# A change to a kernel

A Trainium2 kernel in Tile for eight cores. Each change is traced through the code before it is run; then its result is given, and at the end why.

## The inputs

From the reference program:

~~~python
kernel_name = 'mk_seq_preln_d1_jaxref_r4_3f6865'
~~~

The reference program's inputs, by name, type and shape, before any split over the cores:

~~~text
L0_attn_x: bfloat16 [8, 1024, 256]
L0_attn_Wq: bfloat16 [256, 256]
L0_attn_bq: bfloat16 [256]
L0_attn_Wk: bfloat16 [256, 256]
L0_attn_bk: bfloat16 [256]
L0_attn_Wv: bfloat16 [256, 256]
L0_attn_bv: bfloat16 [256]
L0_attn_Wo: bfloat16 [256, 256]
L0_attn_bo: bfloat16 [256]
L0_attn_dp_w1: bfloat16 [256, 128]
L0_attn_dp_b1: bfloat16 [128]
L0_attn_ln_g: bfloat16 [128]
L0_attn_ln_b: bfloat16 [128]
L0_attn_dp_w2: bfloat16 [128, 1]
L0_attn_dp_b2: bfloat16 [1]
L0_attn_g_w1: bfloat16 [1, 16]
L0_attn_g_b1: bfloat16 [16]
L0_attn_g_w2: bfloat16 [16, 1]
L0_attn_g_b2: bfloat16 [1]
L0_ffn_gate_w: bfloat16 [8, 256]
L0_ffn_gate_bias: bfloat16 [8]
L0_ffn_w1: bfloat16 [8, 128, 256]
L0_ffn_w2: bfloat16 [8, 256, 128]
L0_ffn_w3: bfloat16 [8, 128, 256]
L0_ffn_shared_gate_w: bfloat16 [256, 256]
L0_ffn_shared_up_w: bfloat16 [256, 256]
L0_ffn_shared_down_w: bfloat16 [256, 256]
~~~

## The kernel

This version passes the check below.

~~~python
import concourse.bass as bass
import concourse.tile as tile
from concourse import mybir
from concourse.kernels.custom_comms.mesh import tile_mesh_allgather_device
from concourse.masks import make_identity
BF = mybir.dt.bfloat16
HF = mybir.dt.float16
F32 = mybir.dt.float32
ACTF = mybir.ActivationFunctionType
ALU = mybir.AluOpType
AX = mybir.AxisListType
S = 1024
E = 256
NB = 8
H = 16
EPS = 1e-5
SHIFT = 24.0
RC_MIN = 1e-30
RC_MAX = 1e25
GROUPS = [list(range(8))]
def input_shard_spec():
    w = ("core_a", "core_b", "hbm")
    return {
        "L0_attn_x": (w, None, None),
        "L0_ffn_w1": (w, None, None),
        "L0_ffn_w2": (w, None, None),
        "L0_ffn_w3": (w, None, None),
        "L0_ffn_shared_gate_w": (w, None),
        "L0_ffn_shared_up_w": (w, None),
        "L0_ffn_shared_down_w": (w, None),
    }
CHUNKS = [(0, 2), (2, 2), (4, 2), (6, 1), (7, 1)]
LAG = 2
def kernel(tc, ins, outs):
    nc = tc.nc
    out = outs[0]
    a = {k[len("L0_attn_"):]: v[:] for k, v in ins.items() if k.startswith("L0_attn_")}
    f = {k[len("L0_ffn_"):]: v[:] for k, v in ins.items() if k.startswith("L0_ffn_")}
    V, G, A, T = nc.vector, nc.gpsimd, nc.scalar, nc.tensor
    with (
        tc.sbuf_pool(name="const", bufs=1) as cp,
        tc.sbuf_pool(name="big", bufs=1) as bp,
        tc.sbuf_pool(name="work", bufs=2) as wp,
        tc.sbuf_pool(name="pp", bufs=18) as ppool,
        tc.tile_pool(name="dr", bufs=2, space=bass.MemoryType.DRAM) as drp,
        tc.psum_pool(name="ps_s", bufs=2) as ps_s,
        tc.psum_pool(name="ps_o", bufs=1) as ps_o,
        tc.psum_pool(name="ps_f", bufs=2) as ps_f,
        tc.psum_pool(name="ps_a", bufs=1) as ps_a,
    ):
        def pf(shape, dt=F32):
            return ps_f.tile(shape, dt, name="pf", tag="pf")
        def pa(shape, dt=F32):
            return ps_a.tile(shape, dt, name="pa", tag="pa")
        x_sb = bp.tile([128, NB, E], BF, name="x_sb")
        xr = a["x"][0].rearrange("(b p) e -> p b e", p=128)
        def load(eng, name, shape, src):
            t = cp.tile(shape, BF, name=name)
            eng.dma_start(out=t[:], in_=src)
            return t
        def bcast(eng, name, n, src):
            t = cp.tile([128, n], BF, name=name)
            eng.dma_start(out=t[:], in_=src.partition_broadcast(128))
            return t
        SY, AC = nc.sync, nc.scalar
        SY.dma_start(out=x_sb[:, 0:2, :], in_=xr[:, 0:2, :])
        wk = load(AC, "wk", [128, 2, E], a["Wk"].rearrange("(k p) d -> p k d", p=128))
        bk = load(SY, "bk", [128, 2], a["bk"].rearrange("(c p) -> p c", p=128))
        wq = load(SY, "wq", [128, 2, E], a["Wq"].rearrange("(k p) d -> p k d", p=128))
        AC.dma_start(out=x_sb[:, 2:8, :], in_=xr[:, 2:8, :])
        bq = load(SY, "bq", [128, 2], a["bq"].rearrange("(c p) -> p c", p=128))
        wvh = cp.tile([128, 2, 384], BF, name="wvh")
        AC.dma_start(out=wvh[:, :, 256:384], in_=a["dp_w1"].rearrange("(k p) d -> p k d", p=128))
        SY.dma_start(out=wvh[:, :, 0:256], in_=a["Wv"].rearrange("(k p) d -> p k d", p=128))
        bvh = cp.tile([128, 384], BF, name="bvh")
        AC.dma_start(out=bvh[:, 256:384], in_=a["dp_b1"].partition_broadcast(128))
        SY.dma_start(out=bvh[:, 0:256], in_=a["bv"].partition_broadcast(128))
        w1n = load(SY, "w1n", [128, E], f["w1"][0])
        w3n = load(SY, "w3n", [128, E], f["w3"][0])
        w2n = load(SY, "w2n", [128, 2, 128], f["w2"][0].rearrange("(j p) f -> p j f", p=128))
        shn = cp.tile([96, E], BF, name="shn")
        for i, n_ in enumerate(("shared_gate_w", "shared_up_w", "shared_down_w")):
            SY.dma_start(out=shn[32 * i:32 * i + 32, :], in_=f[n_])
        gv = cp.tile([128, 3], BF, name="gv")
        SY.dma_start(out=gv[:, 0:1], in_=a["ln_g"].rearrange("(p o) -> p o", o=1))
        SY.dma_start(out=gv[:, 1:2], in_=a["ln_b"].rearrange("(p o) -> p o", o=1))
        SY.dma_start(out=gv[:, 2:3], in_=a["dp_w2"])
        dpb2 = bcast(SY, "dpb2", 1, a["dp_b2"])
        gw1 = bcast(SY, "gw1", 16, a["g_w1"].rearrange("o h -> (o h)"))
        gb1 = bcast(SY, "gb1", 16, a["g_b1"])
        gw2 = bcast(SY, "gw2", 16, a["g_w2"].rearrange("h o -> (h o)"))
        gb2 = bcast(SY, "gb2", 1, a["g_b2"])
        wo = load(SY, "wo", [128, 2, E], a["Wo"].rearrange("(k p) d -> p k d", p=128))
        bo = load(SY, "bo", [1, E], a["bo"].rearrange("(o e) -> o e", o=1))
        gbias = bcast(SY, "gbias", 8, f["gate_bias"])
        gwn = load(SY, "gwn", [8, E], f["gate_w"])
        mhalf = cp.tile([128, 8], F32, name="mhalf")
        ident = cp.tile([128, 128], BF, name="ident")
        identh = cp.tile([128, 128], HF, name="identh")
        nshift = cp.tile([128, 1], F32, name="nshift")
        hm8 = cp.tile([128, 8], HF, name="hm8")
        hm = cp.tile([128, 8, 256], HF, name="hm")
        ones = cp.tile([1, 128], BF, name="ones")
        bkf = cp.tile([128, 2], F32, name="bkf")
        gvf = cp.tile([128, 2], F32, name="gvf")
        def consts():
            G.memset(mhalf[:], -0.5)
            G.memset(nshift[:], -SHIFT)
            G.memset(ones[:], 1.0)
            G.memset(hm8[:], 1.0)
            G.affine_select(out=hm8[:], in_=hm8[:], pattern=[[-16, 8]], compare_op=ALU.is_ge, fill=0.0, base=0, channel_multiplier=1)
            G.affine_select(out=hm8[:], in_=hm8[:], pattern=[[16, 8]], compare_op=ALU.is_ge, fill=0.0, base=15, channel_multiplier=-1)
            make_identity(nc, ident[:])
            V.tensor_copy(identh[:], ident[:])
        def rstd_of(var, n, name):
            r = wp.tile([128, n], F32, name=name, bufs=4)
            ve = wp.tile([128, n], F32, name=name + "e")
            V.tensor_scalar(ve[:], var, EPS, None, ALU.add)
            G.tensor_tensor(r[:], ve[:], mhalf[:, 0:n], ALU.pow)
            return r
        xnT = bp.tile([128, 2, S], HF, name="xnT")
        kT = bp.tile([128, 2, S], HF, name="kT")
        qm = [bp.tile([128, 8, S], HF, name=f"qm{c}") for c in range(2)]
        def ln_stats(u0, nu):
            nb = 2 * nu
            mv = wp.tile([128, nb, 2], F32, name=f"mv{nu}", bufs=4)
            sts = []
            for bi in range(nb):
                st = wp.tile([128, 6], F32, name="st", bufs=6)
                V.bn_stats(out=st[:], in_=x_sb[:, 2 * u0 + bi, :])
                sts.append(st)
            for bi in range(nb):
                V.bn_aggr(out=mv[:, bi, :], in_=sts[bi][:])
            return mv, rstd_of(mv[:, :, 1], nb, f"rs{nu}")
        def ln_norm(u, mv, rs, i0):
            xn = wp.tile([128, 2, E], HF, name="xn", bufs=3)
            for bi in range(2):
                i = i0 + bi
                V.tensor_scalar(xn[:, bi, :], x_sb[:, 2 * u + bi, :], mv[:, i, 0:1], rs[:, i:i + 1], ALU.subtract, ALU.mult)
            pt = pf([128, 2, 256], HF)
            for j in range(2):
                for bi in range(2):
                    T.transpose(pt[:, j, bi * 128:(bi + 1) * 128], xn[:, bi, j * 128:(j + 1) * 128], identh[:])
            return pt
        def ln_evict(u, pt, on_act):
            dst = xnT[:, :, u * 256:(u + 1) * 256]
            if on_act:
                A.copy(dst, pt[:])
            else:
                V.tensor_copy(dst, pt[:])
        def qk_mm(u, w):
            p = pf([128, 2, 256], F32)
            for c in range(2):
                for k in range(2):
                    T.matmul(p[:, c, :], w[:, k, c * 128:(c + 1) * 128], xnT[:, k, u * 256:(u + 1) * 256], start=(k == 0), stop=(k == 1))
            return p
        def k_evict(u, p):
            for c in range(2):
                A.activation(kT[:, c, u * 256:(u + 1) * 256], p[:, c, :], ACTF.Identity, bias=bkf[:, c:c + 1])
        def q_evict(u, p):
            q = wp.tile([128, 2, 256], HF, name="q", bufs=3)
            V.tensor_tensor(q[:], p[:], bq[:, :, None].to_broadcast([128, 2, 256]), ALU.add)
            return q
        def q_mask(u, q, c, eng):
            eng.tensor_tensor(qm[c][:, :, u * 256:(u + 1) * 256], q[:, c, None, :].to_broadcast([128, 8, 256]), hm[:], ALU.mult)
        vp = bp.tile([128, NB, H, 17], HF, name="vp")
        gate = bp.tile([128, NB], F32, name="gate")
        hv = bp.tile([128, NB, 384], HF, name="hv")
        mvh = bp.tile([128, NB, 2], F32, name="mvh")
        def vh_block(b):
            p = pf([128, 384], F32)
            for k in range(2):
                T.matmul(p[:], xnT[:, k, b * 128:(b + 1) * 128], wvh[:, k, :], start=(k == 0), stop=(k == 1))
            V.tensor_tensor(hv[:, b, :], p[:], bvh[:], ALU.add)
        def h_stats(b):
            st = wp.tile([128, 6], F32, name="sth", bufs=4)
            V.bn_stats(out=st[:], in_=hv[:, b, 256:384])
            V.bn_aggr(out=mvh[:, b, :], in_=st[:])
        def gate_a():
            return rstd_of(mvh[:, :, 1], 8, "rh")
        def gate_b(r):
            V.tensor_copy(gvf[:], gv[:, 0:2])
            pt = pa([128, NB, 128], HF)
            for b in range(NB):
                hn = wp.tile([128, 128], HF, name="hn", bufs=3)
                V.tensor_scalar(hn[:], hv[:, b, 256:384], mvh[:, b, 0:1], r[:, b:b + 1], ALU.subtract, ALU.mult)
                T.transpose(pt[:, b, :], hn[:], identh[:])
            hg = wp.tile([128, NB, 128], HF, name="hg", bufs=1)
            A.activation(hg[:], pt[:], ACTF.Gelu, scale=gvf[:, 0:1], bias=gvf[:, 1:2])
            return hg
        def gate_c(hg):
            pd = pa([128, NB], F32)
            for b in range(NB):
                T.matmul(pd[:, b:b + 1], hg[:, b, :], gv[:, 2:3], start=True, stop=True)
            dr = wp.tile([128, NB], F32, name="dr", bufs=1)
            V.tensor_scalar(dr[:], pd[:], dpb2[:, 0:1], None, ALU.add)
            g1 = wp.tile([128, NB, 16], F32, name="g1", bufs=1)
            V.tensor_tensor(g1[:], dr[:, :, None].to_broadcast([128, NB, 16]), gw1[:, None, :].to_broadcast([128, NB, 16]), ALU.mult)
            V.tensor_tensor(g1[:], g1[:], gb1[:, None, :].to_broadcast([128, NB, 16]), ALU.add)
            g2 = wp.tile([128, NB, 16], F32, name="g2", bufs=1)
            A.activation(g2[:], g1[:], ACTF.Gelu)
            V.tensor_tensor(g2[:], g2[:], gw2[:, None, :].to_broadcast([128, NB, 16]), ALU.mult)
            g3 = wp.tile([128, NB], F32, name="g3", bufs=1)
            V.tensor_reduce(g3[:], g2[:], AX.X, ALU.add)
            V.tensor_scalar(g3[:], g3[:], gb2[:, 0:1], None, ALU.add)
            A.activation(gate[:], g3[:], ACTF.Tanh)
            for b in range(NB):
                V.tensor_scalar(vp[:, b, :, 0:16], hv[:, b, 0:256].rearrange("p (h d) -> p h d", d=16), gate[:, b:b + 1], None, ALU.mult)
        wmine = bp.tile([128, 960], BF, name="wmine")
        wall = bp.tile([128, 8, 960], BF, name="wall")
        gwT = bp.tile([128, 2, 8], BF, name="gwT")
        thr8 = cp.tile([128, 8, 8], F32, name="thr8")
        sel = cp.tile([8, 8, 128], HF, name="sel")
        def late_consts():
            G.memset(thr8[:], 0.0)
            G.affine_select(out=thr8[:], in_=thr8[:], pattern=[[-1, 8], [1, 8]], compare_op=ALU.is_ge, fill=-1e-37, base=0, channel_multiplier=0)
            G.memset(sel[:], 1.0)
            G.affine_select(out=sel[:], in_=sel[:], pattern=[[-1, 8], [0, 128]], compare_op=ALU.is_equal, fill=0.0, base=0, channel_multiplier=1)
        wsh = bp.tile([128, 2, 2, 256], BF, name="wsh")
        def weight_prep():
            p = pa([128, 960], BF)
            for i, s_ in enumerate([w1n[:, 0:128], w1n[:, 128:256], w3n[:, 0:128], w3n[:, 128:256], w2n[:, 0, :], w2n[:, 1, :]]):
                T.transpose(p[:, i * 128:(i + 1) * 128], s_, ident[:])
            for j in range(2):
                T.transpose(p[:, 768 + j * 96:768 + (j + 1) * 96], shn[:, j * 128:(j + 1) * 128], ident[0:96, 0:96])
            return p
        def weight_send():
            tile_mesh_allgather_device(tc, wall[:], wmine[:], "R p f -> S p R f", replica_groups=GROUPS)
        def weight_tail():
            for j in range(2):
                for i in range(2):
                    o = 768 + j * 96 + i * 32
                    V.tensor_copy(wsh[:, i, j, :].rearrange("p (r f) -> p r f", f=32), wall[:, :, o:o + 32])
            p2 = pa([128, 2, 8], BF)
            for j in range(2):
                T.transpose(p2[:, j, :], gwn[:, j * 128:(j + 1) * 128], ident[0:8, 0:8])
            V.tensor_copy(gwT[:], p2[:])
        def up_w(e, which, j):
            if e < 8:
                o = which * 256 + j * 128
                return wall[:, e, o:o + 128]
            k = e - 8
            return wsh[:, which, j, k * 128:(k + 1) * 128]
        def down_w(e):
            if e < 8:
                return wall[:, e, 512:768]
            o = 768 + (e - 8) * 96 + 64
            return wall[:, :, o:o + 32]
        x2 = bp.tile([128, NB, E], F32, name="x2")
        oT = bp.tile([128, 2, S], HF, name="oT")
        fin = bp.tile([128, NB, E], BF, name="fin")
        def tiles_of(ci):
            qb0, nqb = CHUNKS[ci]
            for c in range(2):
                kbs = list(range(qb0 + nqb))
                if nqb == 1:
                    kbs = [qb0] + kbs[:-1]
                for kb in kbs:
                    skip = max(0, kb - qb0)
                    w = (nqb - skip) * 128
                    per = 1024 // w
                    for h0 in range(0, 8, per):
                        yield (ci, c, kb, skip, w, list(range(h0, h0 + per)))
        def qk_exp(t):
            ci, c, kb, skip, w, hs = t
            qb0, nqb = CHUNKS[ci]
            qs = (qb0 + skip) * 128
            n = len(hs)
            s = ps_s.tile([128, n, w], F32, name="s", tag="s")
            per = 512 // w
            for h0 in range(0, n, per):
                T.matmul(s[:, h0:h0 + per, :], kT[:, c, kb * 128:(kb + 1) * 128],
                         qm[c][:, hs[h0]:hs[h0] + per, qs:qs + w], start=True, stop=True)
            p = ppool.tile([128, n, w], BF, name="p", tag="p")
            A.activation(p[:], s[:], ACTF.Exp, bias=nshift[:], scale=0.25)
            if kb >= qb0:
                G.affine_select(out=p[:, :, 0:128], in_=p[:, :, 0:128], pattern=[[0, n], [1, 128]],
                                compare_op=ALU.is_ge, fill=0.0, base=0, channel_multiplier=-1)
            return p
        rcall = bp.tile([128, NB, H], F32, name="rcall")
        def normalise(ci, c, ob):
            qb0, nqb = CHUNKS[ci]
            rc = rcall[:, qb0:qb0 + nqb, c * 8:(c + 1) * 8]
            V.reciprocal(rc, ob[:, :, :, 16])
            on = wp.tile([128, nqb, 8, 16], HF, name="on")
            V.tensor_tensor(on[:], ob[:, :, :, 0:16], rc[:, :, :, None].to_broadcast([128, nqb, 8, 16]), ALU.mult)
            pt = pa([128, nqb * 128], HF)
            for qb in range(nqb):
                T.transpose(pt[:, qb * 128:(qb + 1) * 128], on[:, qb].rearrange("p h d -> p (h d)"), identh[:])
            V.tensor_copy(oT[:, c, qb0 * 128:(qb0 + nqb) * 128], pt[:])
        obs = {}
        def pv(t, p):
            ci, c, kb, skip, w, hs = t
            qb0, nqb = CHUNKS[ci]
            first = (ci, c) not in obs
            if first:
                obs[(ci, c)] = ps_o.tile([128, nqb, 8, 17], F32, name="ob", tag="ob")
            ob = obs[(ci, c)]
            for hi, h in enumerate(hs):
                for qi in range(nqb - skip):
                    qb = qi + skip
                    T.matmul(ob[:, qb, h, :], p[:, hi, qi * 128:(qi + 1) * 128], vp[:, kb, c * 8 + h, :],
                             start=first, stop=(kb == (qb0 - 1 if nqb == 1 else qb0 + qb)), skip_group_check=True)
                    first = False
            if kb == (qb0 - 1 if nqb == 1 else qb0 + nqb - 1) and hs[-1] == 7:
                normalise(ci, c, ob)
                return c == 1
            return False
        def post(ci):
            qb0, nqb = CHUNKS[ci]
            n = nqb * 128
            tail = ci == len(CHUNKS) - 1
            mv = wp.tile([128, nqb, 2], F32, name="mv2")
            for qb in range(nqb):
                b = qb0 + qb
                p = pf([128, E], F32) if tail else pa([128, E], F32)
                T.matmul(p[:], ones[:], bo[:], start=True, stop=False)
                for c in range(2):
                    T.matmul(p[:], oT[:, c, b * 128:(b + 1) * 128], wo[:, c, :], start=False, stop=(c == 1))
                V.tensor_tensor(x2[:, b, :], p[:], x_sb[:, b, :], ALU.add)
                st = wp.tile([128, 6], F32, name="st2", bufs=4)
                V.bn_stats(out=st[:], in_=x2[:, b, :])
                V.bn_aggr(out=mv[:, qb, :], in_=st[:])
                yield
            rs = rstd_of(mv[:, :, 1], nqb, "rs2")
            yn = wp.tile([128, nqb, E], HF, name="yn")
            for qb in range(nqb):
                V.tensor_scalar(yn[:, qb, :], x2[:, qb0 + qb, :], mv[:, qb, 0:1], rs[:, qb:qb + 1], ALU.subtract, ALU.mult)
            pt = pa([128, 2, n], HF)
            for j in range(2):
                for qb in range(nqb):
                    T.transpose(pt[:, j, qb * 128:(qb + 1) * 128], yn[:, qb, j * 128:(j + 1) * 128], identh[:])
            yT = wp.tile([128, 2, n], HF, name="yT")
            V.tensor_copy(yT[:], pt[:])
            yield
            pl = pa([128, nqb, 8], F32)
            for qb in range(nqb):
                for j in range(2):
                    T.matmul(pl[:, qb, :], yT[:, j, qb * 128:(qb + 1) * 128], gwT[:, j, :], start=(j == 0), stop=(j == 1))
            sg = wp.tile([128, nqb, 8], F32, name="sg")
            A.activation(sg[:], pl[:], ACTF.Tanh, scale=0.5)
            V.tensor_scalar(sg[:], sg[:], 0.5, 0.5, ALU.mult, ALU.add)
            sc = wp.tile([128, nqb, 8], F32, name="sc")
            V.tensor_tensor(sc[:], sg[:], gbias[:, None, :].to_broadcast([128, nqb, 8]), ALU.add)
            sc4 = sc[:].rearrange("p b (g k) -> p b g k", k=2)
            gs = wp.tile([128, nqb, 4], F32, name="gs")
            V.tensor_tensor(gs[:], sc4[:, :, :, 0], sc4[:, :, :, 1], ALU.add)
            def rank(v, m, nm):
                d = wp.tile([128, nqb, m, m], F32, name=nm + "d")
                V.tensor_tensor(d[:], v[:, :, None, :].to_broadcast([128, nqb, m, m]), v[:, :, :, None].to_broadcast([128, nqb, m, m]), ALU.subtract)
                V.tensor_tensor(d[:], d[:], thr8[:, None, 0:m, 0:m].to_broadcast([128, nqb, m, m]), ALU.is_gt)
                r = wp.tile([128, nqb, m], F32, name=nm + "r")
                V.tensor_reduce(r[:], d[:], AX.X, ALU.add)
                return r
            gr = rank(gs[:], 4, "gr")
            yield
            tmp = wp.tile([128, nqb, 4, 2], F32, name="tmpv")
            V.scalar_tensor_tensor(tmp[:], gr[:, :, :, None].to_broadcast([128, nqb, 4, 2]), 1.5, sc4, ALU.is_lt, ALU.mult)
            er = rank(tmp[:].rearrange("p b g k -> p b (g k)"), 8, "er")
            yield
            ws = wp.tile([128, nqb, 8], F32, name="ws")
            V.scalar_tensor_tensor(ws[:], er[:], 1.5, sg[:], ALU.is_lt, ALU.mult)
            den = wp.tile([128, nqb], F32, name="den")
            V.tensor_reduce(den[:], ws[:], AX.X, ALU.add)
            V.tensor_scalar(den[:], den[:], 1e-20, None, ALU.add)
            V.reciprocal(den[:], den[:])
            ew = wp.tile([128, nqb, 8], HF, name="ew")
            V.scalar_tensor_tensor(ew[:], ws[:], 1.25, den[:, :, None].to_broadcast([128, nqb, 8]), ALU.mult, ALU.mult)
            pe = pa([8, n], HF)
            for qb in range(nqb):
                T.transpose(pe[:, qb * 128:(qb + 1) * 128], ew[:, qb, :], identh[:])
            ewT = wp.tile([8, n], HF, name="ewT")
            V.tensor_copy(ewT[:], pe[:])
            if nqb == 1 and not tail:
                ewb = wp.tile([128, 8, n], HF, name="ewb")
                for h in range(2):
                    eb = pa([128, 4, n], F32)
                    for ee in range(4):
                        T.matmul(eb[:, ee, :], sel[:, 4 * h + ee, :], ewT[:], start=True, stop=True)
                    V.tensor_copy(ewb[:, 4 * h:4 * h + 4, :], eb[:])
            elif not tail:
                ewd = drp.tile([8, n], HF, name="ewd")
                SY.dma_start(out=ewd[:], in_=ewT[:])
                ewb = wp.tile([128, 8, n], HF, name="ewb")
                SY.dma_start(out=ewb[:], in_=ewd[:].rearrange("e t -> (e t)").partition_broadcast(128).rearrange("p (e t) -> p e t", e=8))
            yield
            u = wp.tile([128, 10, n], BF, name="u")
            if tail:
                groups = [(8, 2), (0, 4), (4, 4)]
            else:
                g = 256 // n
                groups = [(e0, g) for e0 in [8, 9][::g] + list(range(0, 8, g))]
            for e0, g in groups:
                if tail:
                    pp_ = ps_s.tile([128, 2, g, n], F32, name="s", tag="s")
                else:
                    pp_ = pf([128, 2, g, n], F32)
                for ee in range(g):
                    for which in range(2):
                        for j in range(2):
                            T.matmul(pp_[:, which, ee, :], up_w(e0 + ee, which, j), yT[:, j, :], start=(j == 0), stop=(j == 1))
                th = wp.tile([128, g, n], HF, name="tht" if tail else "th", tag="tht" if tail else "th", bufs=2 if tail else 3)
                A.activation(th[:], pp_[:, 0], ACTF.Tanh, scale=0.5)
                v1 = wp.tile([128, g, n], F32, name="v1t" if tail else "v1", tag="v1t" if tail else "v1", bufs=2 if tail else 4)
                V.scalar_tensor_tensor(v1[:], th[:], 1.0, pp_[:, 0], ALU.add, ALU.mult)
                if e0 >= 8:
                    V.scalar_tensor_tensor(u[:, e0:e0 + g, :], v1[:], 0.5, pp_[:, 1], ALU.mult, ALU.mult)
                else:
                    V.tensor_tensor(v1[:], v1[:], pp_[:, 1], ALU.mult)
                    if tail:
                        eb = pf([128, g, n], F32)
                        for ee in range(g):
                            T.matmul(eb[:, ee, :], sel[:, e0 + ee, :], ewT[:], start=True, stop=True)
                        V.tensor_tensor(u[:, e0:e0 + g, :], v1[:], eb[:], ALU.mult)
                    else:
                        G.tensor_tensor(u[:, e0:e0 + g, :], v1[:], ewb[:, e0:e0 + g, :], ALU.mult)
                yield
            py = pa([128, nqb, E], F32) if tail else pf([128, nqb, E], F32)
            for qb in range(nqb):
                for k in [8, 9] + list(range(8)):
                    T.matmul(py[:, qb, :], u[:, k, qb * 128:(qb + 1) * 128], down_w(k), start=(k == 8), stop=(k == 7))
            V.tensor_tensor(fin[:, qb0:qb0 + nqb, :], py[:], x2[:, qb0:qb0 + nqb, :], ALU.add)
            yield
            every = wp.tile([128, 8, nqb * E], BF, name="every", bufs=2)
            mine = fin[:, qb0:qb0 + nqb, :].rearrange("p b e -> p (b e)")
            tile_mesh_allgather_device(tc, every[:], mine, "R p f -> S p R f", replica_groups=GROUPS)
            for qb in range(nqb):
                t0 = (qb0 + qb) * 128
                SY.dma_start(out=out[:, t0:t0 + 128, :].rearrange("r p e -> p r e"),
                             in_=every[:, :, qb * E:(qb + 1) * E])
            yield
        V.tensor_copy(bkf[:], bk[:])
        PRO = {mybir.EngineType.DVE, mybir.EngineType.Pool, mybir.EngineType.Activation, mybir.EngineType.PE}
        aux = []
        pend = []
        def pull(k):
            while k > 0 and aux:
                try:
                    next(aux[0])
                    k -= 1
                except StopIteration:
                    aux.pop(0)
        def flush(limit):
            while len(pend) > limit:
                t, p = pend.pop(0)
                if pv(t, p):
                    aux.append(post(t[0]))
        early = [t for ci in range(2) for t in tiles_of(ci)][:18]
        def ex(k=1):
            for _ in range(k):
                if early:
                    t = early.pop(0)
                    pend.append((t, qk_exp(t)))
        with tc.manual_schedule(engines=PRO):
            consts()
            mv0, rs0 = ln_stats(0, 1)
            V.tensor_copy(bkf[:], bk[:])
            pt0 = ln_norm(0, mv0, rs0, 0)
            V.tensor_copy(hm[:], hm8[:, :, None].to_broadcast([128, 8, 256]))
            ln_evict(0, pt0, True)
            mvs = {1: ln_stats(1, 1)}
            pq = qk_mm(0, wq)
            q = q_evict(0, pq)
            pk = qk_mm(0, wk)
            k_evict(0, pk)
            q_mask(0, q, 0, V)
            pt1 = ln_norm(1, *mvs[1], 0)
            ex(2)
            q_mask(0, q, 1, V)
            G.memset(vp[:, :, :, 16:17], 1.0)
            ln_evict(1, pt1, False)
            late_consts()
            wp_ = weight_prep()
            ex(1)
            pq = qk_mm(1, wq)
            q = q_evict(1, pq)
            pk = qk_mm(1, wk)
            k_evict(1, pk)
            ex(1)
            A.copy(wmine[:], wp_[:])
            q_mask(1, q, 0, V)
            mvs[2] = ln_stats(2, 1)
            ex(1)
            q_mask(1, q, 1, V)
            mvs[3] = ln_stats(3, 1)
            pt2 = ln_norm(2, *mvs[2], 0)
            ex(1)
            pt3 = ln_norm(3, *mvs[3], 0)
            ln_evict(2, pt2, False)
            ex(1)
            ln_evict(3, pt3, False)
            pq = qk_mm(2, wq)
            q2 = q_evict(2, pq)
            q_mask(2, q2, 1, G)
            pq = qk_mm(3, wq)
            ex(1)
            q3 = q_evict(3, pq)
            q_mask(3, q3, 1, G)
            for b in range(NB):
                vh_block(b)
                if b > 0:
                    h_stats(b - 1)
                if b % 4 != 3:
                    ex(1)
            h_stats(NB - 1)
            r = gate_a()
            weight_send()
            q_mask(2, q2, 0, V)
            pk = qk_mm(2, wk)
            k_evict(2, pk)
            ex(2)
            hg = gate_b(r)
            pk = qk_mm(3, wk)
            k_evict(3, pk)
            q_mask(3, q3, 0, V)
            gate_c(hg)
            weight_tail()
            while early:
                ex(1)
        steps = [2 + 5 + 10 + 4, 21, 21, 14]
        for ci in range(1, len(CHUNKS)):
            ts = list(tiles_of(ci))
            if ci == 1:
                ts = ts[12:]
                while len(pend) > 6:
                    flush(len(pend) - 1)
                    pull(1)
            rate = steps[ci - 1] / max(len(ts) - 5, 2)
            acc = 0.0
            for t in ts:
                pend.append((t, qk_exp(t)))
                flush(LAG)
                acc += rate
                pull(int(acc))
                acc -= int(acc)
        flush(0)
        flag = bp.tile([128, 1], F32, name="flag")
        flags = bp.tile([128, 8, 1], F32, name="flags")
        onec = bp.tile([128, 1], F32, name="onec")
        nok = bp.tile([1, 1], mybir.dt.int32, name="nok")
        def check_rows():
            g = wp.tile([128, NB * H], F32, name="gchk", bufs=1)
            rcf = rcall[:].rearrange("p b h -> p (b h)")
            V.tensor_scalar(g[:], rcf, RC_MIN, None, ALU.is_ge)
            V.scalar_tensor_tensor(g[:], rcf, RC_MAX, g[:], ALU.is_le, ALU.mult)
            V.tensor_reduce(flag[:], g[:], AX.X, ALU.min)
            G.memset(onec[:], 1.0)
            tile_mesh_allgather_device(tc, flags[:], flag[:], "R p f -> S p R f", replica_groups=GROUPS)
        def count_rows():
            pc = ps_o.tile([1, 8], F32, name="ob", tag="ob")
            T.matmul(pc[:], onec[:], flags[:].rearrange("p r f -> p (r f)"), start=True, stop=True)
            nf = wp.tile([1, 1], F32, name="nf", bufs=1)
            V.tensor_reduce(nf[:], pc[:], AX.X, ALU.add)
            V.tensor_copy(nok[:], nf[:])
        check_rows()
        pull(10 ** 6)
        count_rows()
        loads, vals = nc.values_load_multi_w_load_instructions(
            nok[0:1, 0:1], skip_runtime_bounds_check_because="only compared with a constant, never used as an offset")
        for ld in loads:
            tc.keep_in_program_order(ld)
        with tc.If(vals[0] < 1024):
            dm = wp.tile([128, 128], F32, name="dm", bufs=1)
            G.memset(dm[:], 0.0)
            G.affine_select(out=dm[:], in_=dm[:], pattern=[[-1, 128]], compare_op=ALU.is_ge, fill=-1e30, base=0, channel_multiplier=1)
            for ci, (qb0, nqb) in enumerate(CHUNKS):
                for c in range(2):
                    ob = ps_o.tile([128, nqb, 8, 17], F32, name="ob", tag="ob")
                    first = True
                    for qi in range(nqb):
                        qb = qb0 + qi
                        kk = (qb + 1) * 128
                        for h in range(8):
                            sq = ps_s.tile([128, 1024], F32, name="s", tag="s")
                            for k0 in range(0, kk, 512):
                                k1 = min(k0 + 512, kk)
                                T.matmul(sq[:, k0:k1], qm[c][:, h, qb * 128:kk], kT[:, c, k0:k1], start=True, stop=True)
                            V.tensor_tensor(sq[:, qb * 128:kk], sq[:, qb * 128:kk], dm[:], ALU.add)
                            mx = wp.tile([128, 1], F32, name="mx", bufs=4)
                            V.tensor_reduce(mx[:], sq[:, 0:kk], AX.X, ALU.max)
                            V.tensor_scalar(mx[:], mx[:], -0.25, None, ALU.mult)
                            p = ppool.tile([128, 1024], BF, name="p", tag="p")
                            A.activation(p[:, 0:kk], sq[:, 0:kk], ACTF.Exp, bias=mx[:], scale=0.25)
                            ptp = pf([128, NB, 128], BF)
                            for kb in range(qb + 1):
                                T.transpose(ptp[:, kb, :], p[:, kb * 128:(kb + 1) * 128], ident[:])
                            pts = ppool.tile([128, NB, 128], BF, name="p", tag="p")
                            V.tensor_copy(pts[:, 0:qb + 1, :], ptp[:, 0:qb + 1, :])
                            for kb in range(qb + 1):
                                T.matmul(ob[:, qi, h, :], pts[:, kb, :], vp[:, kb, c * 8 + h, :],
                                         start=first, stop=(kb == qb), skip_group_check=True)
                                first = False
                    normalise(ci, c, ob)
                for _ in post(ci):
                    pass
~~~

## The check

Each version is built for the chip and then run in the instruction-level simulator with its race detector on. The run must end, and the outputs must be finite and agree with the reference within bounds. A version can fail by a data race, a semaphore race, a deadlock, NaN or inf, wrong values, a read of memory that it has not written, or a refusal by the build. The simulator fills memory that was never written with NaN and refuses most reads of bytes that still belong to an earlier tile. Tile gives a tile its slot at its first write; tiles of one tag take their slots in the order in which the code first writes them, while other ready work may be reordered; a deadlock over slots is found when the kernel is built. The race detector takes semaphore waits and drains, with what follows from them, as order. Queue order serves between TensorE's matmuls and transposes, except in the row-tile case below; on another engine it does not order a compute instruction's write after an earlier compute instruction's read, whatever the distance. It also counts as data races, when nothing orders them, two engines on one PSUM bank and 32-partition quadrant, reads included; two matmuls from different row tiles of one tiling mode into one bank and quadrant; and two Pool instructions in which different Q7 cores both read or both write the same 16 partitions, the cores being counted from each operand's start partition. A wait on an engine's compute instruction covers its earlier compute instructions. Most reads of SBUF or PSUM bytes last written under another tensor's name are refused, padding included.

## Change 1, to the kernel above

~~~diff
--- before.py
+++ after.py
@@ -15,8 +15,8 @@
 H = 16
 EPS = 1e-5
 SHIFT = 24.0
-RC_MIN = 1e-30
-RC_MAX = 1e25
+SUM_MIN = 1e-25
+SUM_MAX = 1e30
 GROUPS = [list(range(8))]
 def input_shard_spec():
     w = ("core_a", "core_b", "hbm")
@@ -277,13 +277,15 @@
                 G.affine_select(out=p[:, :, 0:128], in_=p[:, :, 0:128], pattern=[[0, n], [1, 128]],
                                 compare_op=ALU.is_ge, fill=0.0, base=0, channel_multiplier=-1)
             return p
-        rcall = bp.tile([128, NB, H], F32, name="rcall")
+        sums = bp.tile([128, NB, H], F32, name="sums")
         def normalise(ci, c, ob):
             qb0, nqb = CHUNKS[ci]
-            rc = rcall[:, qb0:qb0 + nqb, c * 8:(c + 1) * 8]
-            V.reciprocal(rc, ob[:, :, :, 16])
+            rc = sums[:, qb0:qb0 + nqb, c * 8:(c + 1) * 8]
+            V.tensor_scalar(rc, ob[:, :, :, 16], 1e-30, None, ALU.max)
+            rcp = wp.tile([128, nqb, 8], F32, name="rcp")
+            V.reciprocal(rcp[:], rc)
             on = wp.tile([128, nqb, 8, 16], HF, name="on")
-            V.tensor_tensor(on[:], ob[:, :, :, 0:16], rc[:, :, :, None].to_broadcast([128, nqb, 8, 16]), ALU.mult)
+            V.tensor_tensor(on[:], ob[:, :, :, 0:16], rcp[:, :, :, None].to_broadcast([128, nqb, 8, 16]), ALU.mult)
             pt = pa([128, nqb * 128], HF)
             for qb in range(nqb):
                 T.transpose(pt[:, qb * 128:(qb + 1) * 128], on[:, qb].rearrange("p h d -> p (h d)"), identh[:])
@@ -540,9 +542,9 @@
         nok = bp.tile([1, 1], mybir.dt.int32, name="nok")
         def check_rows():
             g = wp.tile([128, NB * H], F32, name="gchk", bufs=1)
-            rcf = rcall[:].rearrange("p b h -> p (b h)")
-            V.tensor_scalar(g[:], rcf, RC_MIN, None, ALU.is_ge)
-            V.scalar_tensor_tensor(g[:], rcf, RC_MAX, g[:], ALU.is_le, ALU.mult)
+            sf = sums[:].rearrange("p b h -> p (b h)")
+            V.tensor_scalar(g[:], sf, SUM_MIN, None, ALU.is_ge)
+            V.scalar_tensor_tensor(g[:], sf, SUM_MAX, g[:], ALU.is_le, ALU.mult)
             V.tensor_reduce(flag[:], g[:], AX.X, ALU.min)
             G.memset(onec[:], 1.0)
             tile_mesh_allgather_device(tc, flags[:], flag[:], "R p f -> S p R f", replica_groups=GROUPS)
~~~

### Trace

1. The hunks, in order.
 - Constants: `RC_MIN`, `RC_MAX` become `SUM_MIN = 1e-25`, `SUM_MAX = 1e30`.
 - `rcall` becomes `sums`, with the same pool `bp`, shape [128, 8, 16] and dtype F32.
 - `normalise`: the slice `rc` now receives max(ob[..., 16], 1e-30). A new work tile `rcp` [128, nqb, 8] F32 (pool `wp`, 2 slots) receives its reciprocal, and the multiply reads `rcp`.
 - `check_rows`: `sf` is a flat view of `sums`, compared with the new bounds.
 - No semaphore, PSUM tag, matmul or DMA is altered.

2. Names. Does any line still read `rcall`, `RC_MIN` or `RC_MAX`? Their only uses were in `normalise` and `check_rows`, and both are rewritten. `sums` is created before `def normalise` and is visible in `check_rows` as a closure variable of the kernel. No dangling name remains.

3. Legality of `V.tensor_scalar(rc, ob[:, :, :, 16], 1e-30, None, ALU.max)`. The input is the PSUM bank of `ob` (2·8·17·4 = 1088 bytes, inside 2 KiB), the output is fp32 SBUF, and the scalar is an immediate. The call has the form of `V.tensor_scalar(ve[:], var, EPS, None, ALU.add)`. `ALU.max` already exists in the fallback as a reduce operator, and the Trainium skill lists max among the elementwise vector work. Shapes: for nqb = 2 input and output are both [128, 2, 8], with input steps 136 and 17 elements and output steps 16 and 1. For nqb = 1 both are [128, 1, 8]. Each address is a multiple of 4 bytes. 1e-30 is a normal fp32 number.
 `V.reciprocal(rcp[:], rc)` reads SBUF and writes SBUF. In the multiply, `ob` is the only PSUM tensor input and `rcp` is SBUF, so the Trainium skill's PSUM rule of at most one tensor input per VectorE instruction is kept. Both operands start at partition 0, so no quadrant mismatch arises.

4. Who writes every byte of `sums` before the check? `normalise(ci, c, ob)` covers `qb0:qb0+nqb` and `c*8:c*8+8`. First trip, ci = 0, c = 0: blocks 0–1, heads 0–7. Then c = 1: heads 8–15. Middle, ci = 2: blocks 4–5. Last, ci = 4: block 7, both halves. CHUNKS covers blocks 0–7 once, and each half is normalised when `hs[-1] == 7` on its last kb. With nqb = 1 the last kb is qb0 − 1, matching the reordered list. `flush(0)` empties `pend` before `check_rows()`. So all 128 columns are written under the name `sums` before the flat read.

5. Ordering on VectorE. The new chain is tensor_scalar to `sums`, reciprocal reading it, then multiply reading `rcp`. The Trainium skill warns that the pipeline drain does not make a same-engine read-after-write safe. Is a wait therefore missing? These are Tile tiles outside any `tile_critical`, and Tile records each access and generates the waits. `normalise` is called only from `flush`, after the `manual_schedule` block has ended, and from the fallback. No hand-written semaphore stands in the path.
 The fallback writes `sums` after `check_rows` read it. That write-after-read is a tracked dependency on one tile as well.

6. Slots of `rcp`. Two slots, sized for the larger [128, 2, 8] shape. First trip: chunk 0, c = 0 takes one slot; c = 1 takes the other; chunk 1, c = 0 needs the first, whose last reader is the multiply two calls back. That reader depends on nothing later than its own call, and the third tile is first written after it in code order. No cycle can form. The nqb = 1 tile uses half the slot and reads only the half it wrote, so no stale padding is read.

7. PSUM `ob`, with bufs = 1. Its readers used to be the reciprocal and the multiply; now they are the tensor_scalar and the multiply, both VectorE. The next `ob` is first written by a TensorE matmul, which must wait for the release after both. The same bank and quadrants are touched by the same engine as before, so no new pair of engines meets on the bank.

8. Space. Growth is 64 bytes × 2 = 128 bytes per partition. Is the total close enough for this to matter? With 32-byte padding:
 - `bp`: x_sb, xnT, kT 12288; qm 32768; vp 4352; hv 6144; wmine 1920; wall 15360; wsh 2048; x2 8192; oT and fin 8192; sums 512; gate, mvh, gwT, flag tiles 256. Sum 92032.
 - `cp`: 16064, of which hm is 4096 and sel 2048.
 - `pp`: 18 × 2048 = 36864.
 - `wp` before the change: xn, q 6144; hn 768; hg 2048; g1, g2 1024; on 1024; yn, yT 4096; erd 1024; ewT 1024; ewb 8192; u 10240; th 1536; tht 2048; v1 4096; v1t 4096; every 16384; gchk, dm 1024; small tiles 2592. Sum 67360.
 Total before: 212320. After: 212448. The Trainium skill gives about 208 KiB usable, so a few hundred bytes remain. Any SBUF held by `make_identity` or the all-gather helper is not printed; on the printed tiles it fits. This remains a small risk, since the margin is thin and the limit is stated as approximate.

9. Values. Old test: 1e-30 ≤ 1/s ≤ 1e25. New test: 1e-25 ≤ s ≤ 1e30. These are the same interval apart from rounding at its ends. For s = 0 the old reciprocal was infinite; now `sums` holds 1e-30, `rcp` 1e30, and 1e-30 < 1e-25 makes the flag 0. Does the clamp hide an underflowed row? No: the clamp lies five decades below `SUM_MIN`, so the row still sends all cores to the fallback. For s = inf, `is_le` with 1e30 yields 0. For a normal row the clamp leaves s unchanged, and `on` is ob·(1/s), as before.
 A row with small s could still overflow fp16 `on` only if ob/s were large, but ob is a weighted sum with the same weights, so the ratio is bounded by the values of `vp`.

10. Fallback count. `g` is a product of 0/1 values, min-reduced to `flag`, gathered as 8 columns and summed with `onec` to 128·8 = 1024 when all is well. `vals[0] < 1024` is unchanged. Inside the fallback, scores are reduced by their row maximum, so sums are near or above 1 and the clamp is inert there.

11. Weighing. No ordering, shape or coverage fault was found. The riskiest new access is the read of `rc` by `V.reciprocal(rcp[:], rc)` straight after its write; it closes through Tile's tracked dependency on `sums`. The remaining doubt is the thin space margin. The forecast is a pass.

Verdict before the run: it passes the check (chance of passing: 90 in 100).

### Result

The version passed the check.

## Why change 1 passed

A near version produced NaN or inf:

~~~text
concourse.bass_interp.WorkerFailure: Worker process crashed during simulation: 1 (exit code 1), 2 (exit code 1), 3 (exit code 1), 4 (exit code 1), 5 (exit code 1), 6 (exit code 1), 7 (exit code 1), 8 (exit code 1)
Worker 1 raised bass_rust.NonfiniteError: rcall_195 has 32768 nonfinite elements, 100%
(The other workers' errors are in this exception's `raised`, and on stderr.)
~~~

From that version to this one:

~~~diff
--- before.py
+++ after.py
@@ -15,7 +15,7 @@
 H = 16
 EPS = 1e-5
-SHIFT = 300.0
-RC_MIN = 1e-30
-RC_MAX = 1e25
+SHIFT = 24.0
+SUM_MIN = 1e-25
+SUM_MAX = 1e30
 GROUPS = [list(range(8))]
 def input_shard_spec():
@@ -278,11 +278,13 @@
                                 compare_op=ALU.is_ge, fill=0.0, base=0, channel_multiplier=-1)
             return p
-        rcall = bp.tile([128, NB, H], F32, name="rcall")
+        sums = bp.tile([128, NB, H], F32, name="sums")
         def normalise(ci, c, ob):
             qb0, nqb = CHUNKS[ci]
-            rc = rcall[:, qb0:qb0 + nqb, c * 8:(c + 1) * 8]
-            V.reciprocal(rc, ob[:, :, :, 16])
+            rc = sums[:, qb0:qb0 + nqb, c * 8:(c + 1) * 8]
+            V.tensor_scalar(rc, ob[:, :, :, 16], 1e-30, None, ALU.max)
+            rcp = wp.tile([128, nqb, 8], F32, name="rcp")
+            V.reciprocal(rcp[:], rc)
             on = wp.tile([128, nqb, 8, 16], HF, name="on")
-            V.tensor_tensor(on[:], ob[:, :, :, 0:16], rc[:, :, :, None].to_broadcast([128, nqb, 8, 16]), ALU.mult)
+            V.tensor_tensor(on[:], ob[:, :, :, 0:16], rcp[:, :, :, None].to_broadcast([128, nqb, 8, 16]), ALU.mult)
             pt = pa([128, nqb * 128], HF)
             for qb in range(nqb):
@@ -541,7 +543,7 @@
         def check_rows():
             g = wp.tile([128, NB * H], F32, name="gchk", bufs=1)
-            rcf = rcall[:].rearrange("p b h -> p (b h)")
-            V.tensor_scalar(g[:], rcf, RC_MIN, None, ALU.is_ge)
-            V.scalar_tensor_tensor(g[:], rcf, RC_MAX, g[:], ALU.is_le, ALU.mult)
+            sf = sums[:].rearrange("p b h -> p (b h)")
+            V.tensor_scalar(g[:], sf, SUM_MIN, None, ALU.is_ge)
+            V.scalar_tensor_tensor(g[:], sf, SUM_MAX, g[:], ALU.is_le, ALU.mult)
             V.tensor_reduce(flag[:], g[:], AX.X, ALU.min)
             G.memset(onec[:], 1.0)
~~~

The place most open to failure is the reciprocal of a row sum of zero. Two lines keep it finite: `SHIFT = 24.0`, which leaves the row sums nonzero on these inputs, and `V.tensor_scalar(rc, ob[:, :, :, 16], 1e-30, None, ALU.max)`, which bounds the reciprocal by about 1e30.

The near version has neither; from the kernel before the change, which passed, it differs in `SHIFT` alone. With `SHIFT = 300.0` the argument 0.25·s − 300 lies far below fp32's smallest exponent unless a score is near 800, so the exponentials underflow and column 16 of `ob` is zero or too small for a finite reciprocal. `V.reciprocal(rc, ob[:, :, :, 16])` then stores inf in `rcall`. The message names `rcall_195`, 100% nonfinite. Its 32768 is not the 16384 elements of [128, 8, 16]; it equals 128·2·8·16, the size of the operand `rc[:, :, :, None].to_broadcast([128, nqb, 8, 16])` for nqb = 2, so the count fits the multiply's read of a two-block chunk's reciprocals. The later test of `rcall` could not help, since the simulator stops on the nonfinite value.

The deciding rule is the message's refusal of nonfinite data. The kernel before the change also passed without the clamp, so there `SHIFT = 24.0` alone sufficed. `SHIFT = 300.0` with the clamp is not run; by the code `sums` would hold 1e-30, below `SUM_MIN`, and the fallback would be taken.

The trace in hindsight. Step 9 decided it: on a normal row the clamp leaves the sum unchanged; on a zero sum it keeps the reciprocal finite, lies below `SUM_MIN`, and so does not hide an underflowed row; the new bounds are the old ones inverted. Its case s = inf holds for the comparison alone: the near version's message shows that the simulator stops on nonfinite data, so such a row would not be expected to reach the test there. Step 4's coverage also holds: five chunks and two halves write all 128 columns of `sums`. Step 8 recounts to 212448 bytes, a few hundred under about 208 KiB; it rested on the unseen space of `make_identity` and the all-gather helper, and the build's acceptance settles that doubt. The pass likewise meets step 5's order question for the simulator; the chip was not run.

To carry over. When a test on a reciprocal is moved to the sum itself, check that the sum is clamped before the reciprocal, that the clamp value still fails the test, and that the bounds are inverted correctly.
